# A change to a kernel

A Trainium2 kernel in raw Bass. Each change is traced through the code before it is run; then its result is given, and at the end why.

## The inputs

The reference program's inputs, by name, type and shape:

~~~text
x: float32 [6250, 128]
src: int32 [106250]
dst: int32 [106250]
edge_attr_64: float32 [106250, 64]
L0_gnn_W1: float32 [3, 128, 256]
L0_gnn_b1: float32 [3, 256]
L0_gnn_gamma: float32 [3, 256]
L0_gnn_beta: float32 [3, 256]
L0_gnn_W2: float32 [3, 256, 128]
L0_gnn_b2: float32 [3, 128]
L1_gnn_nw0: float32 [64, 128]
L1_gnn_ew0: float32 [64, 64]
L1_gnn_fnw0: float32 [128, 128]
L1_gnn_fnb0: float32 [128]
L1_gnn_few0: float32 [128, 128]
L1_gnn_feb0: float32 [128]
L1_gnn_g0: float32 [128]
L1_gnn_b0: float32 [128]
L1_gnn_nw1: float32 [64, 128]
L1_gnn_ew1: float32 [64, 128]
L1_gnn_fnw1: float32 [128, 128]
L1_gnn_fnb1: float32 [128]
L1_gnn_few1: float32 [128, 128]
L1_gnn_feb1: float32 [128]
L1_gnn_g1: float32 [128]
L1_gnn_b1: float32 [128]
L1_gnn_nw2: float32 [64, 128]
L1_gnn_ew2: float32 [64, 128]
L1_gnn_fnw2: float32 [128, 128]
L1_gnn_fnb2: float32 [128]
L1_gnn_few2: float32 [128, 128]
L1_gnn_feb2: float32 [128]
L1_gnn_g2: float32 [128]
L1_gnn_b2: float32 [128]
~~~

## The kernel

This version passes the check below. Parts that the changes do not touch are left out, as marked.

~~~python
from contextlib import ExitStack
import concourse.bass as bass
from concourse import mybir
F32, I32, BF16 = mybir.dt.float32, mybir.dt.int32, mybir.dt.bfloat16
U8, F8 = mybir.dt.uint8, mybir.dt.float8e4
ALU = mybir.AluOpType
ACT = mybir.ActivationFunctionType
AX = mybir.AxisListType.X
N, E, D, DE, HID, HALF = 6250, 106250, 128, 64, 256, 64
ROW = D + HALF
L = 3
P = 128
TILE = 125
SPLIT = TILE // 16 * 16
CH = 250
NCH = N // CH
J = 4
GE = P * J
NG = -(-E // GE)
LAST = E - (NG - 1) * GE
W = P // 3
WW = 2 * W
NP = N + WW
GT = NG // 2
RING = 8
NPAIR, SLOTS = NG // 2, RING // 2
EPS_MSG, EPS = 1e-7, 1e-5
# ... lines 28 to 35 left out
PAIRS = 55
GROUP0 = 106
COLS = (NG - GROUP0) * J
NEAR = 39
REACH = COLS + 2 * NEAR
BLOCKS = -(-N // P)
NR = P * BLOCKS
PITCH = 1024
SPAN = 8192
UNIT = 4
# ... lines 46 to 49 left out
    edges = 17 * CH * (c + 1)
# ... lines 51 to 56 left out
    for r, (at, widths) in enumerate(REGIONS):
# ... lines 58 to 63 left out
    for ready, node, least, sparse in sorted(jobs):
# ... lines 65 to 68 left out
LEFT = [j[1] for j in dense_jobs() if j[0] > PAIRS]
MATS = ["nw0", "few1", "fnw0", "fnw1", "fnw2", "nw2", "nw1", "ew0", "ew1", "ew2", "few0_e0", "few0_e1", "few0_h"]
class At:
    def __init__(self, base, off):
        self.base, self.off = base, off
    def __sub__(self, lag):
        return At(self.base, self.off - lag)
    def inside(self, n):
        return self.base is not None or 0 <= self.off < n
    def times(self, m, c=0):
        return self.off * m + c if self.base is None else self.base * m + (self.off * m + c)
# ... lines 80 to 90 left out
def wait(e, sem, i, m=1, c=None):
    v = i.times(m, m if c is None else c)
    if not isinstance(v, int) or v > 0:
        e.wait_ge(sem, v)
def gnn_kernel(nc, a, out):
    with ExitStack() as ctx:
# ... lines 97 to 102 left out
        x_mid = dram("x_mid", [N, D])
# ... lines 104 to 106 left out
        h_table = dram("h_table", [N, ROW])
        h_parts = dram("h_parts", [N + W, 3, ROW], BF16)
        e0_few = dram("e0_few", [NG, P, GE])
        rel_rows = dram("rel_rows", [NG, J, P], BF16)
        xT_all = sb("xT", [P, 2 * NCH * D])
        xT = xT_all[:, 0:N]
        acc = sb("acc", [P, 2, 2 * NCH * D])
        second = acc[:, 1, :]
        x_rows = acc[0:TILE, 0, :].rearrange("p (t d) -> p t d", d=D)
        mid_rows = second[0:TILE, :].rearrange("p (t d) -> p t d", d=D)
        mats = sb("mats", [P, len(MATS) * P])
        lin = {n: mats[:, k * P:(k + 1) * P] for k, n in enumerate(MATS)}
        nw1_pair, ew0_pair, ew1_pair, ew2_pair, few0_h = (lin[n] for n in ("nw1", "ew0", "ew1", "ew2", "few0_h"))
        few0_e = [lin["few0_e0"], lin["few0_e1"]]
        Z0 = sb("Z0", [P, NP])
        Z1, Z2 = acc[:, 0, :], xT_all[:, :]
        ring = sb("ring", [P, RING, J, 320])
        msg = ring[:, :, :, 0:D]
        ex = ring[:, :, :, D:2 * D]
        onehot = sb("onehot", [P, RING, J, P])
        spare = sb("spare", [P, 4, GE])
        onehotT, relb = (spare[0:3 * W, 2 * k:2 * k + 2, :].rearrange("p b q -> p (b q)").bitcast(BF16)
                         .rearrange("p (b q) -> p b q", b=4) for k in range(2))
        window_all = sb("window", [P, RING, ROW], BF16)
        window = window_all[0:3 * W, :, :]
        work = sb("work", [P, 6, GE])
        src_idx = sb("src_idx", [P, NG, J], I32)
        idx_ring = sb("idx_ring", [P, RING, J], I32)
        rel = sb("rel", [P, NG, J])
# ... lines 136 to 142 left out
        row_i, row_f = ([slot[0:GT, 2 * t + h, 0:GE] for h in range(2)] for t in (1, 2))
        relw = [slot[0:GT, 6, h * GE // 2:(h + 1) * GE // 2].bitcast(BF16) for h in range(2)]
        ident = sb("ident", [P, P])
# ... lines 146 to 150 left out
        stat6 = sb("stat6", [P, 2, NCH, 6])
        ends = sb("ends", [1, NHC])
        mv = sb("mv", [P, 3, 2 * NCH])
        rstat = slot[0:TILE, 7, 0:2 * NCH * 6].rearrange("p (t s) -> p t s", s=6)
        sc = sb("sc", [P, 2 * NCH])
        sh = sb("sh", [P, 2 * NCH])
# ... lines 157 to 159 left out
        xmax = sb("xmax", [P, 2 * NCH])
# ... lines 161 to 163 left out
        b1, gam, bet, b2 = params[:, 0:2], params[:, 2:4], params[:, 4:6], params[:, 6:7]
        W1 = params[:, 7:7 + HID]
        W2 = params[:, 7 + HID:7 + 2 * HID].rearrange("p (h m) -> p h m", h=2)
        vecs = sb("vecs", [P, 4 * L])
        numerators = sb("numerators", [P, GE])
        near = [second[:, k * REACH:(k + 1) * REACH] for k in range(5)]
        near_src, near_dst = near[0].bitcast(I32), near[1].bitcast(I32)
        src_f, dst_f, key = near[2:5]
        at = 5 * REACH
# ... lines 173 to 182 left out
        need = second[0:1, at:at + 2 * NG].rearrange("p (k g) -> p k g", k=2)
        ps = [ctx.enter_context(nc.psum_tensor(f"ps{i}", [P, 512], F32)) for i in range(8)]
        def cols(i):
            return bass.ds(i.times(CH), CH) if not isinstance(i.times(CH), int) else slice(i.off * CH, (i.off + 1) * CH)
        def rows_of(t, i):
            v = t.rearrange("(c p k) d -> c p k d", p=TILE, k=2)
            return v[i.off, :, :, :] if i.base is None else v[bass.ds(i.times(1), 1), :, :, :].rearrange("o p k d -> (o p) k d")
        def by_node(v):
            return v.rearrange("p (c k q) -> p c q k", k=2, q=TILE)
        def in_order(v):
            return v.rearrange("p (c q k) -> p c q k", k=2, q=TILE)
# ... lines 194 to 197 left out
        def stores(e, S, names, n):
            for b, name in enumerate(names):
                e.wait_ge(S(name), 32 * len(range(b, n, len(names))))
        def by_sixteens(e, to, of, done, rows=TILE):
            split = rows // 16 * 16
            e.dma_start(to[0:split], of[0:split]).then_inc(done, 16)
            e.dma_start(to[split:rows], of[split:rows]).then_inc(done, 16)
        def begin(e, S):
            e.sem_inc(S("issued"), 1)
        def in_acc(node):
            return node + (WW if node >= CUT else 0)
        phases = []
        general_phases = []
        TABLE = ["table0", "table1", "table2", "table3"]
        def setup_pool(e, S):
# ... lines 213 to 221 left out
            e.iota(ends[:, :], pattern=[[HC, NHC]], base=HC, channel_multiplier=0,
                   allow_small_or_imprecise_dtypes=True).then_inc(S("const"), 1)
            e.memset(Z0[:, :], 0.0).then_inc(S("zeros"), 1)
            e.memset(xT_all[:, N:NP], 0.0).then_inc(S("zeros"), 1)
            e.iota(spread, pattern=[[1, COLS]], base=3 * SPAN, channel_multiplier=0,
                   allow_small_or_imprecise_dtypes=True).then_inc(S("zeros"), 1)
# ... lines 228 to 239 stand in the diff
            then(e.tensor_tensor(iota_t[:, 3:4], iota_t[:, 1:2], iota_t[:, 2:3], ALU.add))
            then(e.tensor_tensor(iota_p[:, :], iota_t[:, 0:1], iota_t[:, 3:4], ALU.add))
            e.wait_ge(S("indices"), 16 * 4)
            for h in range(2):
                e.tensor_copy(row_f[h], row_i[h].bitcast(I32)).then_inc(S("row_f"), 1)
            e.tensor_copy(rel[:, :, :], dst_i).then_inc(S("rel"), 1)
# ... lines 246 to 249 left out
                e.tensor_scalar(relw[h], row_f[h], small[0:GT, h:h + 1], None, ALU.subtract).then_inc(S("relw"), 1)
# ... lines 251 to 258 left out
            e.sem_inc(S("worst"), 1)
# ... lines 260 to 308 left out
        SHIFT = "max_col max_row max_one max_all shift".split()
        def row_stats(e, S, rows, i, t=None):
# ... lines 311 to 317 left out
            def then(ins):
                v[0] += 1
                ins.then_inc(S("scale"), 1)
                e.wait_ge(S("scale"), v[0])
# ... lines 322 to 331 left out
            e.sem_inc(S("var"), 1)
# ... lines 333 to 336 left out
            e.sem_inc(S("norm"), 1)
# ... lines 338 to 352 left out
        def reached(e, sem, n):
            if n > 0:
                e.wait_ge(sem, n)
# ... lines 356 to 420 left out
        def attributes_pe(e, S):
            def step(i):
# ... lines 423 to 432 left out
                if (i - 1).inside(NPAIR):
# ... lines 434 to 443 left out
                    for t in range(2):
                        half = slice(t * HALF, (t + 1) * HALF)
                        e.matmul(ps[2 + t][:, :], few0_e[t][half, :], er0T[b][half, :, :], start=True, stop=True).then_inc(S("few_e0"), 1)
            pipeline(e, NPAIR, SLOTS, SLOTS, 1, step)
        def repeats_pe(e, S):
            for k in range(1, NEAR + 1):
                e.wait_ge(S("hit"), k)
                e.matmul(ps[0][:, 0:COLS], ident_b, same[k % 4][:, k:k + COLS], start=(k == 1), stop=(k == NEAR))
                e.matmul(ps[1][:, 0:COLS], ident_b, same[k % 4][:, 0:COLS], start=(k == 1), stop=(k == NEAR)).then_inc(S("counted"), 1)
# ... lines 453 to 464 stand in the diff
            then(e.tensor_copy(src_f, near_src))
            then(e.tensor_copy(dst_f, near_dst))
            then(e.tensor_scalar(key, dst_f, dst_f[:, 0:1], float(SPAN), ALU.subtract, ALU.mult))
# ... lines 468 to 473 left out
                e.tensor_tensor(same[k % 4][:, 0:n], key[:, NEAR - k:NEAR + COLS], key[:, NEAR:NEAR + n], ALU.is_equal).then_inc(S("hit"), 1)
# ... lines 475 to 499 left out
            e.sem_inc(S("addresses"), 1)
# ... lines 501 to 507 left out
            e.sem_inc(S("bad"), 1)
        def bad_dve(e, S):
            e.wait_ge(S("bad_row"), 1)
            e.tensor_reduce(small[0:1, 22:23], ps[6][0:1, P:2 * P], AX, ALU.max).then_inc(S("worse"), 1)
            e.wait_ge(S("worse"), 1)
            e.tensor_tensor(small[0:1, 10:11], small[0:1, 10:11], small[0:1, 22:23], ALU.max).then_inc(S("worse"), 1)
# ... lines 514 to 517 left out
            e.tensor_copy(columns, iota_w[:, :]).then_inc(S("worse"), 1)
# ... lines 519 to 546 left out
                    e.tensor_tensor(to, to, summed0(k), ALU.add).then_inc(S("agg0"), 1)
            pipeline(e, NPAIR, SLOTS, SLOTS, late, step)
        def setup_phase(again):
            TILES = 2 * NCH
            PART = TILES // 5
            STEP = 4
# ... lines 553 to 590 left out
            def pool(e, S):
                setup_pool(e, S)
                if again:
                    return
                scatters(e, S)
                stores(e, S, TABLE, STEPS)
                e.wait_ge(S("idx"), 1)
                e.wait_ge(S("rel_out"), 32)
                e.wait_ge(S("er"), 1)
                for i in range(SLOTS):
                    pair_gathers(e, S, i)
                scattered(e, S)
            def dve(e, S):
                for k in range(5):
                    e.wait_ge(S(f"x{k}"), 32)
                    for t in range(k * PART, (k + 1) * PART):
# ... lines 607 to 616 stand in the diff
                e.wait_ge(S("xmax"), 5)
                e.tensor_tensor(xmax[0:TILE, :], xmax[0:TILE, :], sc[0:TILE, :], ALU.mult).then_inc(S("xmax"), 1)
                e.wait_ge(S("xmax"), 6)
                e.tensor_tensor(xmax[0:TILE, :], xmax[0:TILE, :], sh[0:TILE, :], ALU.add).then_inc(S("xmax"), 1)
                e.wait_ge(S("xmax"), 7)
# ... lines 622 to 628 stand in the diff
                    attributes_dve(e, S)
            def act(e, S):
                for k in range(5):
                    at = slice(k * PART, (k + 1) * PART)
                    by_sixteens(e, x_rows[:, at, :], a["x"][:, k * PART * D:(k + 1) * PART * D].rearrange("p (t d) -> p t d", d=D), S(f"x{k}"))
                row_roots(e, S)
                if not again:
# ... lines 636 to 639 left out
                    for r in range(len(REGIONS)):
                        for h in range(2):
                            half = NR * PITCH // 2
# ... lines 643 to 645 left out
                for i in range(STEPS + 2):
                    if i < STEPS:
# ... lines 648 to 650 left out
                        for k, t in enumerate(tiles(i)):
                            ins = e.activation(hrow[i % 4][:, k, :], x_rows[:, t, :], ACT.Relu, bias=sh[0:TILE, t:t + 1],
                                               scale=sc[0:TILE, t:t + 1])
# ... lines 654 to 665 left out
            def pe(e, S):
                e.wait_ge(S("const"), 6)
                def turn(i):
# ... lines 669 to 678 left out
                for i in range(4, STEPS):
                    turn(i)
                e.wait_ge(S("worst"), 1)
                e.transpose(ps[0][0:1, 0:P], small[:, 8:9], ident[:, :]).then_inc(S("worst_row"), 1)
                shift_pe(e, S)
                if not again:
                    e.wait_ge(S("xT"), STEPS)
# ... lines 686 to 694 stand in the diff
        def node_general(who, e, S):
            if who == "dve":
                def step(i):
                    q = acc[:, 0, cols(i)]
                    e.reciprocal(q, acc[:, 0, cols(i)]).then_inc(S("quot"), 1)
# ... lines 700 to 732 left out
        def bias(l, k):
            return vecs[:, 4 * l + k:4 * l + k + 1]
# ... lines 735 to 759 left out
        def turn_rows(bank, rows, width=P):
# ... lines 761 to 940 left out
            def hid(h, node):
                return xT_all[:, node:node + CH] if h else acc[:, 0, in_acc(node):in_acc(node) + CH]
# ... lines 943 to 987 left out
            def pool(e, S):
                for i in range(SLOTS if layer == 0 else 0, PAIRS):
                    reached(e, S("sums"), i - SLOTS + 1)
                    e.wait_ge(S("idx"), i + 1)
                    pair_gathers(e, S, i)
            def act(e, S):
                if layer == 0:
                    e.sem_inc(S("idx"), SLOTS)
# ... lines 996 to 1095 left out
                e.tensor_copy(columns, iota_w[:, :]).then_inc(S("zero"), 1)
# ... lines 1097 to 1126 left out
                    e.tensor_tensor(sums[b][:, :, 0:WW], sums[b - 1][:, :, bass.ds(by, WW)], summed(k), ALU.add).then_inc(S("acc"), 1)
# ... lines 1128 to 1213 left out
        def nodes_phase(last, whole):
# ... lines 1215 to 1221 left out
            def hid(h, node):
                if h:
                    return xT_all[:, node:node + CH]
                at = node if whole else in_acc(node)
                return acc[:, 0, at:at + CH]
            def tiles_of(i):
                return slice(2 * i.off, 2 * i.off + 2) if i.base is None else bass.ds(i.times(2), 2)
            def pool(e, S):
                if last:
                    for i in range(NCH):
                        k = At(None, i)
                        if i % 5 == 0:
                            e.wait_ge(S(f"x_in{i // 5}"), 32)
                        wait(e, S("x_new"), k)
                        begin(e, S)
                        e.tensor_tensor(mid_rows[:, tiles_of(k), :], mid_rows[:, tiles_of(k), :], hrow[i % 4],
                                        ALU.add).then_inc(S("rows"), 1)
                    return
                def step(i):
                    wait(e, S("x_new"), i)
                    begin(e, S)
                    e.tensor_copy(xT[:, cols(i)], xc[i.off % 4]).then_inc(S("x_kept"), 1)
                pipeline(e, NCH, 4, 4, 0, step)
# ... lines 1245 to 1250 left out
                    e.tensor_copy(b2_cols, b2.broadcast_to([P, TILE])).then_inc(S("b2_cols"), 1)
                    e.wait_ge(S("b2_rows"), 1)
                    e.tensor_copy(b2_rows[0:TILE, :], ps[7][0:TILE, 0:D]).then_inc(S("b2_kept"), 1)
# ... lines 1254 to 1256 left out
                def then(ins):
                    v[0] += 1
                    ins.then_inc(S("scale"), 1)
                    e.wait_ge(S("scale"), v[0])
# ... lines 1261 to 1264 left out
                e.sem_inc(S("var"), 1)
# ... lines 1266 to 1270 left out
                e.sem_inc(S("norm"), 1)
# ... lines 1272 to 1373 left out
            def sync(e, S):
                if last:
# ... lines 1376 to 1379 left out
                    kept = x_mid.rearrange("(c p k) d -> p c (k d)", p=TILE, k=2)
                    rows = mid_rows.rearrange("p (c k) d -> p c (k d)", k=2)
                    for c in range(0, NCH, 2):
                        to = min(c + 2, NCH)
# ... lines 1384 to 1386 left out
                def step(i):
                    if i.base is None and i.off in SHARED:
                        return
                    wait(e, S("rows"), i)
                    begin(e, S)
                    by_sixteens(e, rows_of(msg_table[0:N, :], i), hrow[i.off % 4], S(TABLE[i.off % 4]))
                for i in range(NCH):
                    step(At(None, i))
                stores(e, S, TABLE, NCH)
# ... lines 1396 to 1404 stand in the diff
            xc = [work[:, 0, b * 256:b * 256 + CH] for b in range(2)]
            x1 = [work[:, 1 + b // 2, b % 2 * 256:b % 2 * 256 + CH] for b in range(4)]
            kept_parts = onehot[0:TILE, :, :, :].rearrange("p s j w -> p (s j w)")
            parts = [kept_parts[:, b * 3 * ROW:(b + 1) * 3 * ROW].bitcast(BF16).rearrange("p (k q d) -> p k q d", k=2, q=3) for b in range(4)]
            rest = [spare[0:TILE, b, 0:2 * ROW].rearrange("p (k d) -> p k d", k=2) for b in range(2)]
            zero = spare[0:W, 2, 0:3 * ROW // 2].bitcast(BF16)
# ... lines 1411 to 1469 left out
                e.tensor_tensor(odd_rel, odd_rel, steps_of_pairs, ALU.subtract).then_inc(S("by_group"), 1)
# ... lines 1471 to 1477 left out
                        e.tensor_scalar(x1[k.off % 4], ps[4][:, 256:256 + CH], bias(0, 2), bias(0, 3), ALU.mult, ALU.add).then_inc(S("x1"), 1)
# ... lines 1479 to 1482 left out
                        e.tensor_copy(in_order(xc[k.off % 2]), by_node(ps[k.off % 2][:, 0:CH])).then_inc(S("xc"), 1)
# ... lines 1484 to 1486 left out
                        e.tensor_scalar(Z0[HALF:P, cols(k)], ps[2 + k.off % 2][HALF:P, 0:CH], 0.0, None, ALU.max).then_inc(S("h0"), 1)
# ... lines 1488 to 1494 left out
                        e.tensor_copy(hrow[b][:, :, 0:D], new[:, :, 0:D]).then_inc(S("few_rows"), 1)
                        e.tensor_scalar(hrow[b][:, :, D:ROW], new[:, :, D:ROW], 0.0, None, ALU.max).then_inc(S("h1_rows"), 1)
# ... lines 1497 to 1500 left out
                        e.tensor_tensor(rest[k.off % 2], hrow[k.off % 4], parts[k.off % 4][:, :, 0, :], ALU.subtract).then_inc(S("rest"), 1)
                pipeline(e, NCH, 4, 12, 8, step)
            def pool(e, S):
                def step(i):
                    b = i.off % 4
                    begin(e, S)
                    e.memset(Z1[0:HALF, cols(i)], 0.0).then_inc(S("z"), 1)
                    e.memset(Z2[:, cols(i)], 0.0).then_inc(S("z"), 1)
                    wait(e, S("rest"), i)
                    wait(e, S(f"lasting_parts{b}"), i, 8, -8 * b)
                    begin(e, S)
                    e.tensor_copy(parts[b][:, :, 1, :], rest[b % 2]).then_inc(S("mid"), 1)
                    wait(e, S("mid"), i)
                    begin(e, S)
                    e.tensor_tensor(parts[b][:, :, 2, :], rest[b % 2], parts[b][:, :, 1, :], ALU.subtract).then_inc(S("low"), 1)
                for i in range(NCH):
                    step(At(None, i))
                e.memset(Z1[0:HALF, N:NP], 0.0).then_inc(S("z"), 1)
                e.memset(Z2[:, N:NP], 0.0).then_inc(S("z"), 1)
                e.wait_ge(S("z"), 2 * NCH + 2)
            def sync(e, S):
                e.wait_ge(S("zero"), 1)
                e.dma_start(h_parts[N:N + W, :, :].rearrange("r k d -> r (k d)"), zero).then_inc(S("zeros"), 16)
                def step(i):
                    if i.inside(NCH):
                        wait(e, S("h1_rows"), i)
                        begin(e, S)
                        by_sixteens(e, rows_of(h_table, i), hrow[i.off % 4], S(TABLE[i.off % 4]))
                    if (i - 1).inside(NCH):
                        k = i - 1
                        b = k.off % 4
                        wait(e, S("low"), k)
                        begin(e, S)
                        by_sixteens(e, rows_of(h_parts[0:N, :, :].rearrange("r q d -> r (q d)"), k),
                                    parts[b].rearrange("p k q d -> p k (q d)"), S(f"lasting_parts{b}"))
                pipeline(e, NCH, 4, 8, 1, step)
                stores(e, S, TABLE, NCH)
                e.wait_ge(S("lasting_mid"), 32 * (NCH // 2 + 1))
                e.wait_ge(S("zeros"), 16)
# ... lines 1540 to 1543 left out
        def edge_layers_phase():
# ... lines 1545 to 1564 left out
            def sync(e, S):
                def step(i):
                    if i.inside(NG):
# ... lines 1568 to 1573 left out
                            parts_stored(e, S)
                        at = bass.ds(i.times(1), 1)
                        src = rel_rows[at, :, :].rearrange("o j p -> o (j p)").broadcast_to([3 * W, GE])
# ... lines 1577 to 1584 stand in the diff
                        begin(e, S)
                        by_sixteens(e, nodes_of(out, c), xm, S("stored"), HALVES)
                    c = chunk(i, 11)
                    if c is not None:
                        wait(e, S("stored"), c, 4, 0)
# ... lines 1590 to 1593 left out
            def pool(e, S):
                def step(i):
                    wait(e, S("turn2"), i - RING)
                    gathers(e, S, i, h_table, rows)
                pipeline(e, NG, RING, RING, 0, step)
            def turn(e, S, i, bank, c0, out_rows, w0):
                s = i.off % RING
                for j in range(J):
                    e.matmul(bank[:, j * P:(j + 1) * P], ring[:, s, j, c0:c0 + P], ident[:, :], is_transpose=True,
                             start=(j == 0), stop=False, skip_group_check=True)
                return e.matmul(bank[0:out_rows, :], window[:, s, w0:w0 + out_rows], onehotT[:, s % 4, :], start=False, stop=True,
                                skip_group_check=True)
            def pe(e, S):
                def step(i):
# ... lines 1608 to 1614 stand in the diff
                    if (i - 1).inside(NG):
                        k = i - 1
                        wait(e, S("A"), k)
                        wait(e, S("e1"), k - 1)
# ... lines 1619 to 1716 left out
            def dve(e, S):
# ... lines 1718 to 1722 left out
                def step(i):
# ... lines 1724 to 1727 left out
                    if (i - 8).inside(NG):
                        k = i - 8
                        w = window_start(e, k)
                        wait(e, S("sums"), k)
                        wait(e, S("agg"), k - 1, 2)
                        for half, Z in ((slice(0, HALF), Z1), (slice(HALF, P), Z2)):
                            place = Z[half, bass.ds(w, W)]
                            e.tensor_tensor(place, place, ps[7][half, 0:W], ALU.add).then_inc(S("agg"), 1)
# ... lines 1736 to 1742 stand in the diff
                        wait(e, S("turn2"), k)
                        wait(e, S("few1"), k - 2)
# ... lines 1745 to 1748 left out
                        e.tensor_scalar(y, y, bias(1, 2), bias(1, 3), ALU.mult, ALU.add).then_inc(S("x2"), RING)
# ... lines 1750 to 1752 left out
                        e.tensor_scalar(z, z, bias(2, 2), bias(2, 3), ALU.mult, ALU.add).then_inc(S("x3"), RING)
# ... lines 1754 to 1765 left out
                        e.tensor_tensor(parts[k.off % 2][2], left, parts[k.off % 2][1], ALU.subtract).then_inc(S("low"), 1)
                    if (i - 5).inside(NG):
                        k = i - 5
                        wait(e, S("high"), k)
                        wait(e, S("low"), k - 1)
                        e.tensor_tensor(left, ring[:, k.off % RING, :, ROW:ROW + D], parts[k.off % 2][0],
# ... lines 1772 to 1778 stand in the diff
                parts_stored(e, S)
                edge_layers_general()("sync", e, S)
            general["sync"] = general_sync
            return (("edge layers", names, dict(sync=sync, pool=pool, act=act, pe=pe, dve=dve)),
                    ("general edge layers", ["issued"] + ALL, general))
        def output_phase(whole):
# ... lines 1785 to 1846 left out
            def dve(e, S):
                def step(i):
                    if i < len(left):
                        width = left[i][1]
                        t = y[i % 2][:, 0:width]
                        e.wait_ge(S("y"), i + 1)
                        e.tensor_scalar(t, t, bias(1, 2), bias(1, 3), ALU.mult, ALU.add).then_inc(S("x2"), 1)
                    if 0 <= i - 2 < len(left):
                        k = i - 2
                        t = z[k % 2][:, 0:left[k][1]]
                        e.wait_ge(S("z"), k + 1)
                        e.tensor_scalar(t, t, bias(2, 2), bias(2, 3), ALU.mult, ALU.add).then_inc(S("x3"), 1)
                    if 0 <= i - 3 < len(left):
                        k = i - 3
                        rows = left[k][1] // 2
                        e.wait_ge(S("turn"), k + 1)
                        e.wait_ge(S(f"mid{k % 3}"), 32 * (k // 3 + 1))
                        e.tensor_tensor(xm[k % 3][0:rows, :], xm[k % 3][0:rows, :], ps[6 + k % 2][0:rows, 0:2 * D], ALU.add).then_inc(S("out"), 1)
                for i in range(len(left) + 3):
                    step(i)
            def sync(e, S):
                def load(k):
                    at, width = left[k]
                    by_sixteens(e, xm[k % 3], rows_at(x_mid, at, width), S(f"mid{k % 3}"), width // 2)
                for k in range(3):
                    load(k)
                for k in range(len(left)):
                    at, width = left[k]
                    e.wait_ge(S("out"), k + 1)
                    begin(e, S)
                    by_sixteens(e, rows_at(out, at, width), xm[k % 3], S(f"stored{k % 3}"), width // 2)
                    if k + 3 < len(left):
                        e.wait_ge(S(f"stored{k % 3}"), 32 * (k // 3 + 1))
                        load(k + 3)
                for b in range(3):
# ... lines 1882 to 1888 stand in the diff
        shared = [[sem(f"phase{turn}_sem{k}") for k in range(max(len(used) for _, used, _ in (phases + general_phases)[turn::2]))]
                  for turn in range(2)]
        gather_sems = {}
        def names_of(used, turn, again):
            def S(name):
                if name.startswith(("gather", "lasting")):
                    name = name + "_again" if again else name
                    if name not in gather_sems:
                        gather_sems[name] = sem(name)
                    return gather_sems[name]
                return shared[turn][used.index(name)]
            return S
        block = ctx.enter_context(nc.Block())
        def program(e, who):
# ... lines 1903 to 1909 left out
            done = []
            def run(list_of_phases, again):
                for name, used, parts in list_of_phases:
                    if who == "sync" and done:
                        last, turn = done[-1]
# ... lines 1915 to 2000 left out
~~~

## The check

Each version is built for the chip and then run in the instruction-level simulator with its race detector on. The run must end, and the outputs must be finite and agree with the reference within bounds. A version can fail by a data race, a semaphore race, a deadlock, NaN or inf, wrong values, a read of memory that it has not written, or a refusal by the build. The simulator fills memory that was never written with NaN and refuses most reads of bytes that still belong to an earlier tile.

## Change 1, to the kernel above

~~~diff
--- before.py
+++ after.py
@@ -228,12 +228,11 @@
             e.wait_ge(S("zeros"), 3)
         odd_rel = rel[:, :, :].rearrange("p (t k) j -> p t k j", k=2)[:, :, 1, :]
         steps_of_pairs = pair_step[:, :].rearrange("p (t o) -> p t o", o=1).broadcast_to([P, NPAIR, J])
-        def setup_dve(e, S):
+        def setup_dve(e, S, done):
             def then(ins):
+                done[0] += 1
                 ins.then_inc(S("v"), 1)
-                then.n += 1
-                e.wait_ge(S("v"), then.n)
-            then.n = 0
+                e.wait_ge(S("v"), done[0])
             e.wait_ge(S("const"), 6)
             then(e.tensor_scalar(iota_t[:, 1:2], iota_t[:, 0:1], float(W), -float(W), ALU.is_ge, ALU.mult))
             then(e.tensor_scalar(iota_t[:, 2:3], iota_t[:, 0:1], 2.0 * W, -float(W), ALU.is_ge, ALU.mult))
@@ -453,12 +452,11 @@
         def bad_pe(e, S):
             e.wait_ge(S("bad"), 1)
             e.transpose(ps[6][0:1, P:2 * P], small[:, 19:20], ident[:, :]).then_inc(S("bad_row"), 1)
-        def addresses_dve(e, S):
-            done = [0]
+        def addresses_dve(e, S, done):
             def then(ins):
                 done[0] += 1
-                ins.then_inc(S("address"), 1)
-                e.wait_ge(S("address"), done[0])
+                ins.then_inc(S("v"), 1)
+                e.wait_ge(S("v"), done[0])
             later, earlier = ps[0][:, 0:COLS], ps[1][:, 0:COLS]
             e.wait_ge(S("near"), 32)
             then(e.tensor_copy(ident_b, ident[:, :]))
@@ -607,10 +605,11 @@
                         e.bn_stats(rstat[:, t, :], x_rows[:, t, :]).then_inc(S("stats"), 1)
                 e.wait_ge(S("stats"), TILES)
                 row_scales(e, S)
+                done = [0]
                 e.wait_ge(S("const"), 6)
                 e.wait_ge(S("zeros"), 3)
                 if not again:
-                    addresses_dve(e, S)
+                    addresses_dve(e, S, done)
                 for k in range(5):
                     at = slice(k * PART, (k + 1) * PART)
                     e.tensor_reduce(xmax[0:TILE, at], x_rows[:, at, :], AX, ALU.max).then_inc(S("xmax"), 1)
@@ -622,7 +621,7 @@
                 e.memset(small[:, 11:12], 0.0).then_inc(S("xmax"), 1)
                 e.wait_ge(S("xmax"), 8)
                 e.tensor_reduce(small[0:TILE, 11:12], xmax[0:TILE, :], AX, ALU.max).then_inc(S("max_col"), 1)
-                setup_dve(e, S)
+                setup_dve(e, S, done)
                 shift_rest(e, S)
                 if not again:
                     bad_dve(e, S)
@@ -686,9 +685,11 @@
                     bad_pe(e, S)
                     e.wait_ge(S("weights"), 16)
                     attributes_pe(e, S)
-            names = ("zeros need near rest_rows indices starts src weights vecs row_f rel relw rel_out const worst worst_row v x0 x1 x2 x3 x4 xmax "
-                     "stats var root scale norm h turn xT idx zero_fill addresses address hit counted bad bad_row worse issued e0 e0T er erT onehot sums agg0 "
-                     "few_e0 term ea0 ea1 ea2 ea3 term_out0 term_out1").split() + TABLE + SHIFT
+            names = ("zeros need near indices starts src weights vecs row_f rel relw rel_out const worst worst_row v x0 x1 x2 x3 x4 "
+                     "xmax stats var root scale norm h turn xT").split() + TABLE + SHIFT
+            if not again:
+                names += ("rest_rows idx zero_fill addresses hit counted bad bad_row worse issued e0 e0T er erT onehot sums agg0 "
+                          "few_e0 term ea0 ea1 ea2 ea3 term_out0 term_out1").split()
             return ("setup", names, dict(sync=sync, pool=pool, act=act, pe=pe, dve=dve))
         phases.append(setup_phase(False))
         general_phases.append(setup_phase(True))
@@ -1396,9 +1397,12 @@
             names = "W1 hid issued x_in0 x_in1 x_in2 x_in3 x_in4 b2_cols b2_rows b2_kept with_b2 row_stats x_new x_kept stats scale var root norm W2 turn cmax hr rows".split() + TABLE + SHIFT
             return ("nodes", names, dict(sync=sync, pool=pool, act=act, pe=pe, dve=dve))
         for layer in range(L):
-            for made in (edges_phase(layer), [nodes_phase(layer == L - 1, whole) for whole in (False, True)]):
-                phases.append(made[0])
-                general_phases.append(made[1])
+            edges, edges_again = edges_phase(layer)
+            phases.append(edges)
+            general_phases.append(edges_again)
+            if layer < L - 1:
+                phases.append(nodes_phase(False, False))
+            general_phases.append(nodes_phase(layer == L - 1, True))
         def hidden_phase():
             nrow = [ring[0:TILE, 4 + b, 2, 0:2 * D].rearrange("p (k d) -> p k d", k=2) for b in range(4)]
             hrow = [ring[0:TILE, 4 + b, 0:2, 0:ROW] for b in range(4)]
@@ -1577,8 +1581,8 @@
                         e.dma_start(relb[:, i.off % 4, :], src).then_inc(S(f"rel{i.off % 4}"), 16)
                         w = e.value_load(starts[0:1, at], min_val=0, max_val=N - 1)
                         for q in range(3):
-                            e.dma_start(window[q * W:(q + 1) * W, s, :], h_parts[bass.ds(w, W), q, :]).then_inc(S(f"window{s}"), 16)
-                        e.dma_start(X1[s], e0_few[at, :, :].rearrange("o p q -> (o p) q")).then_inc(S(f"term{s}"), 16)
+                            e.dma_start(window[q * W:(q + 1) * W, s, :], h_parts[bass.ds(w, W), q, :]).then_inc(S(f"loaded{s}"), 16)
+                        e.dma_start(X1[s], e0_few[at, :, :].rearrange("o p q -> (o p) q")).then_inc(S(f"loaded{s}"), 16)
                     c = chunk(i, 18)
                     if c is not None:
                         wait(e, S("out"), c, 1, RING)
@@ -1608,7 +1612,7 @@
                     if i.inside(NG):
                         s = i.off % RING
                         gathered(e, S, i)
-                        wait(e, S(f"window{s}"), i, 6, 48 - 6 * s)
+                        wait(e, S(f"loaded{s}"), i, 8, 64 - 8 * s)
                         wait(e, S("one_hotT"), i)
                         wait(e, S("X1"), i - 1)
                         turn(e, S, i, ps[0], 0, P, 0).then_inc(S("turn1"), 1)
@@ -1736,7 +1740,7 @@
                     if i.inside(NG):
                         s = i.off % RING
                         wait(e, S("turn1"), i)
-                        wait(e, S(f"term{s}"), i, 2, 16 - 2 * s)
+                        wait(e, S(f"loaded{s}"), i, 8, 64 - 8 * s)
                         e.tensor_tensor(X1[s], X1[s], ps[0][:, :], ALU.add).then_inc(S("X1"), 1)
                     if (i - 2).inside(NG):
                         k = i - 2
@@ -1772,7 +1776,7 @@
                                         ALU.subtract).then_inc(S("left"), 1)
                 pipeline(e, NG, RING, 4 * RING, 8, step)
             names = ["issued", "idx", "high", "left", "mid", "low", "sums", "one_hotT", "onehot", "X1", "X2", "turn1", "turn2", "few1", "A", "C",
-                     "ew1", "ew2", "e1", "e2", "agg", "fnw1", "nw2", "fnw2", "turn3", "y", "h2", "z", "x2", "x3", "out", "mid_in", "stored"] + [f"{n}{s}" for n in ("window", "term") for s in range(RING)] + \
+                     "ew1", "ew2", "e1", "e2", "agg", "fnw1", "nw2", "fnw2", "turn3", "y", "h2", "z", "x2", "x3", "out", "mid_in", "stored"] + [f"loaded{s}" for s in range(RING)] + \
                     [f"rel{s}" for s in range(4)]
             general = general_part(edge_layers_general())
             def general_sync(e, S):
@@ -1882,7 +1886,265 @@
                     e.wait_ge(S(f"stored{b}"), 32 * len(range(b, len(left), 3)))
             names = "issued fnw1 nw2 fnw2 turn y h2 z x2 x3 out mid0 mid1 mid2 stored0 stored1 stored2".split()
             return ("output", names, dict(sync=sync, act=act, pe=pe, dve=dve))
-        for made in ((hidden_phase(),) * 2, edge_layers_phase(), [output_phase(whole) for whole in (False, True)]):
+        def final_nodes_phase():
+            LAG = 3
+            hr = [work[:, b, 0:2 * CH].rearrange("p (h n) -> p h n", h=2) for b in range(4)]
+            to_add = [work[0:TILE, 4 + b // 2, b % 2 * 256:b % 2 * 256 + 2 * D].rearrange("p (k d) -> p k d", k=2) for b in range(4)]
+            b2_cols, b2_rows = (spare[:, 3, k * P:k * P + n] for k, n in ((0, TILE), (1, D)))
+            nrow = [ring[0:TILE, 4 + b, 2, 0:2 * D].rearrange("p (k d) -> p k d", k=2) for b in range(4)]
+            hrow = [ring[0:TILE, 4 + b, 0:2, 0:ROW] for b in range(4)]
+            xc = [ring[:, b, 1, 0:CH] for b in range(2)]
+            x1 = [ring[:, b, 2, 0:CH] for b in range(4)]
+            kept_parts = onehot[0:TILE, :, :, :].rearrange("p s j w -> p (s j w)")
+            parts = [kept_parts[:, b * 3 * ROW:(b + 1) * 3 * ROW].bitcast(BF16).rearrange("p (k q d) -> p k q d", k=2, q=3) for b in range(4)]
+            rest = [spare[0:TILE, b, 0:2 * ROW].rearrange("p (k d) -> p k d", k=2) for b in range(2)]
+            zero = spare[0:W, 2, 0:3 * ROW // 2].bitcast(BF16)
+            rows_stat = stat6[0:TILE, :, :, :].rearrange("p h c s -> p (h c) s")
+            rows_mv = mv[0:TILE, 0:2, :].rearrange("p k t -> p (k t)").rearrange("p (t s) -> p t s", s=2)
+            rows_sc, rows_sh = xmax[0:TILE, :], mv[0:TILE, 2, :]
+            def hid(h, node):
+                at = in_acc(node)
+                return xT_all[:, node:node + CH] if h else acc[:, 0, at:at + CH]
+            def of(c, n=CH):
+                return slice(c * n, (c + 1) * n)
+            def out_of_W2(c):
+                return ps[c % 4 // 2][0:TILE, c % 2 * 256:c % 2 * 256 + 2 * D]
+            def half(bank, k):
+                return ps[bank][:, k % 2 * 256:k % 2 * 256 + CH]
+            def pe(e, S):
+                for n, node in enumerate(LEFT):
+                    if n >= 5:
+                        e.wait_ge(S("hid"), n - 4)
+                    for h in range(2):
+                        ins = e.matmul(ps[n % 5][:, h * 256:h * 256 + CH], W1[:, h * P:(h + 1) * P], hid(0, node), start=True, stop=True)
+                    ins.then_inc(S("W1"), 1)
+                e.wait_ge(S("b2_cols"), 1)
+                e.matmul(ps[7][0:TILE, 0:D], b2_cols, ident[:, :], start=True, stop=True).then_inc(S("b2_rows"), 1)
+                for i in range(NCH + LAG + 5):
+                    if i < NCH:
+                        if i == 0:
+                            e.wait_ge(S("hid"), len(LEFT))
+                        e.wait_ge(S("hr"), i + 1)
+                        reached(e, S("with_b2"), i - 3)
+                        for t in range(2):
+                            for h in range(2):
+                                ins = e.matmul(out_of_W2(i)[:, t * D:(t + 1) * D], hr[i % 4][:, h, t:CH:2], W2[:, h, :],
+                                               start=(h == 0), stop=(h == 1))
+                        ins.then_inc(S("W2"), 1)
+                    k = i - LAG - 1
+                    if 0 <= k < NCH:
+                        e.wait_ge(S("n"), k + 1)
+                        reached(e, S("xc"), k - 1)
+                        for t in range(2):
+                            ins = e.transpose(half(2, k)[:, t * TILE:(t + 1) * TILE], nrow[k % 4][:, t, :], ident[0:TILE, 0:TILE])
+                        ins.then_inc(S("n_turn"), 1)
+                    k = i - LAG - 2
+                    if 0 <= k < NCH:
+                        e.wait_ge(S("xc"), k + 1)
+                        reached(e, S("h0"), k - 1)
+                        e.matmul(half(3, k), lin["nw0"][:, :], xc[k % 2], start=True, stop=True).then_inc(S("nw0"), 1)
+                    k = i - LAG - 3
+                    if 0 <= k < NCH:
+                        e.wait_ge(S("h0"), k + 1)
+                        reached(e, S("x1"), k)
+                        e.matmul(ps[4][:, 0:CH], lin["fnw0"][:, :], Z0[:, of(k)], start=True, stop=True).then_inc(S("fnw0"), 1)
+                    k = i - LAG - 5
+                    if 0 <= k < NCH:
+                        e.wait_ge(S("x1"), k + 1)
+                        reached(e, S("h1"), k)
+                        e.matmul(ps[5][:, 0:CH], nw1_pair[:, :], x1[k % 4], start=True, stop=True).then_inc(S("nw1"), 1)
+                        reached(e, S("h1_rows"), k - 1)
+                        for t in range(2):
+                            to = ps[6 + k % 2][0:TILE, t * ROW:(t + 1) * ROW]
+                            e.matmul(to[:, 0:D], Z0[:, k * CH + t:(k + 1) * CH:2], few0_h[:, :], start=True, stop=True)
+                            ins = e.matmul(to[:, D:ROW], x1[k % 4][:, t:CH:2], nw1_pair[:, 0:HALF], start=True, stop=True)
+                        ins.then_inc(S("by_node"), 1)
+            def act(e, S):
+                for n, node in enumerate(LEFT):
+                    e.wait_ge(S("W1"), n + 1)
+                    for h in range(2):
+                        ins = e.activation(hid(h, node), ps[n % 5][:, h * 256:h * 256 + CH], ACT.Identity, bias=b1[:, h:h + 1])
+                    ins.then_inc(S("hid"), 1)
+                e.wait_ge(S("var"), 1)
+                e.activation(sc[:, 0:2], sc[:, 0:2], ACT.Sqrt).then_inc(S("root"), 1)
+                e.wait_ge(S("norm"), 1)
+                for i in range(NCH + LAG + 7):
+                    if i < NCH:
+                        reached(e, S("W2"), i - 3)
+                        for h in range(2):
+                            ins = e.activation(hr[i % 4][:, h, :], hid(h, i * CH), ACT.Relu, bias=sh[:, h:h + 1], scale=sc[:, h:h + 1])
+                        ins.then_inc(S("hr"), 1)
+                    k = i - 2
+                    if 0 <= k < NCH:
+                        e.wait_ge(S("row_var"), k + 1)
+                        e.activation(rows_sc[:, 2 * k:2 * k + 2], rows_sc[:, 2 * k:2 * k + 2], ACT.Sqrt).then_inc(S("row_root"), 1)
+                    k = i - LAG
+                    if 0 <= k < NCH:
+                        e.wait_ge(S("row_norm"), k + 1)
+                        reached(e, S("n_turn"), k - 3)
+                        for t in range(2):
+                            q = 2 * k + t
+                            ins = e.activation(nrow[k % 4][:, t, :], mid_rows[:, q, :], ACT.Relu, bias=rows_sh[:, q:q + 1], scale=rows_sc[:, q:q + 1])
+                        ins.then_inc(S("n"), 1)
+                    k = i - LAG - 3
+                    if 0 <= k < NCH:
+                        e.wait_ge(S("fnw0"), k + 1)
+                        e.activation(ps[4][:, 256:256 + CH], ps[4][:, 0:CH], ACT.Relu, bias=bias(0, 0)).then_inc(S("y"), 1)
+                    k = i - LAG - 5
+                    if 0 <= k < NCH:
+                        e.wait_ge(S("nw1"), k + 1)
+                        e.wait_ge(S("z"), 2 * k + 2)
+                        e.activation(Z1[HALF:P, of(k)], ps[5][HALF:P, 0:CH], ACT.Relu).then_inc(S("h1"), 1)
+                    k = i - LAG - 7
+                    if 0 <= k < NCH:
+                        b = k % 4
+                        e.wait_ge(S("few_rows"), k + 1)
+                        e.wait_ge(S("h1_rows"), k + 1)
+                        reached(e, S(f"lasting_parts{b}"), 32 * (k // 4))
+                        e.activation(parts[b][:, :, 0, :], hrow[b], ACT.Copy).then_inc(S("high"), 1)
+            def dve(e, S):
+                for n, node in enumerate(LEFT):
+                    e.wait_ge(S("hid"), n + 1)
+                    for h in range(2):
+                        e.bn_stats(stat6[:, h, node // CH, :], hid(h, node)).then_inc(S("stats"), 1)
+                e.memset(zero, 0.0).then_inc(S("zero"), 1)
+                e.tensor_tensor(odd_rel, odd_rel, steps_of_pairs, ALU.subtract).then_inc(S("by_group"), 1)
+                e.tensor_copy(b2_cols, b2.broadcast_to([P, TILE])).then_inc(S("b2_cols"), 1)
+                e.wait_ge(S("b2_rows"), 1)
+                e.tensor_copy(b2_rows[0:TILE, :], ps[7][0:TILE, 0:D]).then_inc(S("b2_kept"), 1)
+                e.wait_ge(S("b2_kept"), 1)
+                e.wait_ge(S("stats"), 2 * len(LEFT))
+                v = [0]
+                def then(ins):
+                    v[0] += 1
+                    ins.then_inc(S("scale"), 1)
+                    e.wait_ge(S("scale"), v[0])
+                for h in range(2):
+                    then(e.bn_aggr(mv[:, h, 0:2], stat6[:, h, :, :].rearrange("p c s -> p (c s)")))
+                mean, var = (mv[:, 0:2, k] for k in range(2))
+                then(e.tensor_scalar(sc[:, 0:2], var, EPS, None, ALU.add))
+                e.sem_inc(S("var"), 1)
+                e.wait_ge(S("root"), 1)
+                then(e.reciprocal(sc[:, 0:2], sc[:, 0:2]))
+                then(e.tensor_tensor(sc[:, 0:2], sc[:, 0:2], gam[:, :], ALU.mult))
+                then(e.tensor_tensor(sh[:, 0:2], mean, sc[:, 0:2], ALU.mult))
+                then(e.tensor_tensor(sh[:, 0:2], bet[:, :], sh[:, 0:2], ALU.subtract))
+                e.sem_inc(S("norm"), 1)
+                e.wait_ge(S("by_group"), 1)
+                for i in range(NCH + LAG + 7):
+                    if i < NCH:
+                        e.wait_ge(S("W2"), i + 1)
+                        e.tensor_tensor(to_add[i % 4], out_of_W2(i).rearrange("p (k d) -> p k d", k=2),
+                                        b2_rows[0:TILE, :].rearrange("p (o d) -> p o d", o=1).broadcast_to([TILE, 2, D]),
+                                        ALU.add).then_inc(S("with_b2"), 1)
+                    k = i - LAG - 4
+                    if 0 <= k < NCH:
+                        e.wait_ge(S("y"), k + 1)
+                        reached(e, S("by_node"), k - 3)
+                        e.tensor_scalar(x1[k % 4], ps[4][:, 256:256 + CH], bias(0, 2), bias(0, 3), ALU.mult, ALU.add).then_inc(S("x1"), 1)
+                    if i < NCH:
+                        if i % 5 == 0:
+                            e.wait_ge(S(f"x_in{i // 5}"), 32)
+                        e.wait_ge(S("with_b2"), i + 1)
+                        rows = mid_rows[:, 2 * i:2 * i + 2, :]
+                        e.scalar_tensor_tensor(out=rows, in0=to_add[i % 4], scalar=0.0, in1=rows, op0=ALU.max, op1=ALU.add).then_inc(S("rows"), 1)
+                    k = i - LAG - 1
+                    if 0 <= k < NCH:
+                        e.wait_ge(S("n_turn"), k + 1)
+                        reached(e, S("nw0"), k - 1)
+                        e.tensor_copy(in_order(xc[k % 2]), by_node(half(2, k))).then_inc(S("xc"), 1)
+                    k = i - 2
+                    if 0 <= k < NCH:
+                        e.wait_ge(S("row_root"), k + 1)
+                        e.reciprocal(rows_sc[:, 2 * k:2 * k + 2], rows_sc[:, 2 * k:2 * k + 2]).then_inc(S("row_scale"), 1)
+                    k = i - 1
+                    if 0 <= k < NCH:
+                        e.wait_ge(S("rows"), k + 1)
+                        for t in range(2):
+                            e.bn_stats(rows_stat[:, 2 * k + t, :], mid_rows[:, 2 * k + t, :]).then_inc(S("row_stats"), 1)
+                    k = i - LAG - 2
+                    if 0 <= k < NCH:
+                        e.wait_ge(S("nw0"), k + 1)
+                        e.tensor_scalar(Z0[HALF:P, of(k)], half(3, k)[HALF:P], 0.0, None, ALU.max).then_inc(S("h0"), 1)
+                    k = i - 1
+                    if 0 <= k < NCH:
+                        e.wait_ge(S("row_stats"), 2 * k + 2)
+                        for t in range(2):
+                            e.bn_aggr(rows_mv[:, 2 * k + t, :], rows_stat[:, 2 * k + t, :]).then_inc(S("row_aggr"), 1)
+                    k = i - 2
+                    if 0 <= k < NCH:
+                        q = slice(2 * k, 2 * k + 2)
+                        e.wait_ge(S("row_scale"), k + 1)
+                        e.scalar_tensor_tensor(out=rows_sh[:, q], in0=rows_mv[:, q, 0], scalar=-1.0, in1=rows_sc[:, q], op0=ALU.mult,
+                                               op1=ALU.mult).then_inc(S("row_norm"), 1)
+                    k = i - LAG - 6
+                    if 0 <= k < NCH:
+                        b = k % 4
+                        e.wait_ge(S("by_node"), k + 1)
+                        reached(e, S(TABLE[b]), 32 * (k // 4))
+                        reached(e, S("rest"), k - 3)
+                        new = ps[6 + k % 2][0:TILE, 0:2 * ROW].rearrange("p (k d) -> p k d", k=2)
+                        e.tensor_copy(hrow[b][:, :, 0:D], new[:, :, 0:D]).then_inc(S("few_rows"), 1)
+                        e.tensor_scalar(hrow[b][:, :, D:ROW], new[:, :, D:ROW], 0.0, None, ALU.max).then_inc(S("h1_rows"), 1)
+                    k = i - 1
+                    if 0 <= k < NCH:
+                        q = slice(2 * k, 2 * k + 2)
+                        e.wait_ge(S("row_aggr"), 2 * k + 2)
+                        e.tensor_scalar(rows_sc[:, q], rows_mv[:, q, 1], EPS, None, ALU.add).then_inc(S("row_var"), 1)
+            def pool(e, S):
+                for k in range(NCH):
+                    b = k % 4
+                    e.wait_ge(S("W2"), k + 1)
+                    e.memset(Z1[0:HALF, of(k)], 0.0).then_inc(S("z"), 1)
+                    e.memset(Z2[:, of(k)], 0.0).then_inc(S("z"), 1)
+                    j = k - 4
+                    if j >= 0:
+                        split_rows(e, S, j)
+                for j in range(NCH - 4, NCH):
+                    split_rows(e, S, j)
+                e.wait_ge(S("h1"), NCH)
+                e.memset(Z1[0:HALF, N:NP], 0.0).then_inc(S("z"), 1)
+                e.memset(Z2[:, N:NP], 0.0).then_inc(S("z"), 1)
+                e.wait_ge(S("z"), 2 * NCH + 2)
+            def split_rows(e, S, j):
+                b = j % 4
+                e.wait_ge(S("high"), j + 1)
+                e.tensor_tensor(rest[j % 2], hrow[b], parts[b][:, :, 0, :], ALU.subtract).then_inc(S("rest"), 1)
+                e.wait_ge(S("rest"), j + 1)
+                e.tensor_copy(parts[b][:, :, 1, :], rest[j % 2]).then_inc(S("mid"), 1)
+                e.wait_ge(S("mid"), j + 1)
+                e.tensor_tensor(parts[b][:, :, 2, :], rest[j % 2], parts[b][:, :, 1, :], ALU.subtract).then_inc(S("low"), 1)
+            def sync(e, S):
+                for k in range(5):
+                    at = slice(10 * k, 10 * (k + 1))
+                    by_sixteens(e, mid_rows[:, at, :], a["x"][:, 10 * k * D:10 * (k + 1) * D].rearrange("p (t d) -> p t d", d=D), S(f"x_in{k}"))
+                e.wait_ge(S("zero"), 1)
+                e.dma_start(h_parts[N:N + W, :, :].rearrange("r k d -> r (k d)"), zero).then_inc(S("zeros"), 16)
+                kept = x_mid.rearrange("(c p k) d -> p c (k d)", p=TILE, k=2)
+                rows = mid_rows.rearrange("p (c k) d -> p c (k d)", k=2)
+                for i in range(NCH + LAG + 8):
+                    if i < NCH and (i % 2 == 1 or i == NCH - 1):
+                        c = i - i % 2
+                        e.wait_ge(S("rows"), i + 1)
+                        by_sixteens(e, kept[:, c:i + 1, :], rows[:, c:i + 1, :], S("lasting_mid"))
+                    k = i - LAG - 6
+                    if 0 <= k < NCH:
+                        e.wait_ge(S("h1_rows"), k + 1)
+                        by_sixteens(e, rows_of(h_table, At(None, k)), hrow[k % 4], S(TABLE[k % 4]))
+                    k = i - LAG - 7
+                    if 0 <= k < NCH:
+                        b = k % 4
+                        e.wait_ge(S("low"), k + 1)
+                        by_sixteens(e, rows_of(h_parts[0:N, :, :].rearrange("r q d -> r (q d)"), At(None, k)),
+                                    parts[b].rearrange("p k q d -> p k (q d)"), S(f"lasting_parts{b}"))
+                stores(e, S, TABLE, NCH)
+                e.wait_ge(S("lasting_mid"), 32 * (NCH // 2 + 1))
+                e.wait_ge(S("zeros"), 16)
+            names = ("W1 hid stats b2_cols b2_rows b2_kept scale var root norm by_group zero zeros x_in0 x_in1 x_in2 x_in3 x_in4 "
+                     "hr W2 with_b2 rows row_stats row_aggr row_var row_root row_scale row_norm n n_turn xc nw0 h0 fnw0 y x1 nw1 h1 "
+                     "by_node few_rows h1_rows high rest mid low z").split() + TABLE
+            return ("final nodes", names, dict(sync=sync, pool=pool, act=act, pe=pe, dve=dve))
+        for made in ((final_nodes_phase(), hidden_phase()), edge_layers_phase(), [output_phase(whole) for whole in (False, True)]):
             phases.append(made[0])
             general_phases.append(made[1])
         bar = sem("bar")
~~~

### Trace

1. Hunks in order.
   - `setup_dve` and `addresses_dve` share one counter `done` on semaphore `v`; `address` disappears.
   - Setup's `names` is shortened when `again`.
   - `phases` drops the last `nodes_phase(…, False)`; `general_phases` keeps all of its own.
   - `window{s}` and `term{s}` merge into `loaded{s}`, 4 DMAs per slot.
   - `final_nodes_phase` is new and replaces last-nodes plus hidden in `phases`. It uses ps0 to ps7, work, ring, spare, onehot, stat6, mv, xmax, acc, xT_all, Z0.

2. Counter `v`. `done = [0]` is set in setup's `dve`; `addresses_dve` raises it to some n, and `setup_dve` goes on from n+1. Each `then` increments and waits the same number on the one engine. With `again`, the count starts at 0. No printed line of another engine waits on `v`; the hidden lines cannot be read. The printed uses agree.

3. Names and semaphores. There are now 9 fast phases (setup, 5 of edges/nodes, final, edge layers, output) and 10 general. Does parity still match? `(phases + general_phases)[turn::2]` is formed from the lists themselves, so edge layers moves to turn 1 and general setup to index 9, turn 1. The trimmed names bear on exactly that pool. Every printed setup use of a dropped name is under `not again`, as `pool` returns and `bad_dve` is guarded; the hidden lines 636 to 665 are not visible. In the new phase every `S(...)` name was looked up in its list: 46 plus TABLE, 50 in all, and `lasting_*` goes through `gather_sems`. None is missing.

4. `loaded{s}`. Three windows and one X1 give 4·16 = 64 per use. The wait is `8, 64 - 8 * s`: i=0 gives 64; i=7, s=7 gives 56+64-56 = 64; i=8 gives 128; i=15, s=7 gives 120+8 = 128. Only the full total is awaited; the Trainium skill's DMA page warns that when DMAs in flight share a semaphore, the early completions of one can fill the count awaited for another. PE's `turn1` follows that wait, so DVE's copy of it is met already. The line reusing the slot is hidden, but its window must outlive `turn2`, later than both waits.

5. Memory layout. `hr` is work 0..3, 500 of 512 columns; `to_add` is work 4..5, two 256-column halves. ring slots 0..3 hold xc (j=1) and x1 (j=2); slots 4..7 hold hrow (j=0,1) and nrow (j=2, 256 of 320). spare: rest in 0 and 1 (384 of 512), zero in 2 (288), b2_cols 0..125 and b2_rows 128..256 in 3. parts end at 4·576 = 2304 of 4096. No overlap. `rows_mv` reuses mv after the `then` chain has consumed mean and var; stat6 is likewise consumed by `bn_aggr` first. xmax takes rows_sc, so sc and sh survive for ACT.

6. Hidden values against zeroing. Can Pool's `Z1[0:HALF, of(k)]` erase unread `hid(0, …)`? From CUT on, chunk k lies at kCH+84 to kCH+334. The memset covers kCH to kCH+250: the tail of chunk k-1 and the head of chunk k. `e.wait_ge(S("W2"), k + 1)` follows `hr(k)`. Chunk k+1 begins at kCH+334. The tail N:NP is cleared after `h1` reaches 25. ACT's write of `Z1[HALF:P, of(k)]` waits `z >= 2k+2`, so it too is after `hr(k)`. DVE's bn_stats of LEFT precede `norm`, hence every `hr`.

7. Pipeline order, step i. PE: W2(i), turn(i-4), nw0(i-5), fnw0(i-6), nw1 and by_node(i-8). ACT: hr(i), root(i-2), n(i-3), y(i-6), h1(i-8), high(i-10). DVE: b2(i), x1(i-7), rows(i), xc(i-4), recip(i-2), stats(i-1), h0(i-5), aggr(i-1), norm(i-2), rows out(i-9), var(i-1).
   Middle trip i=12. DVE x1(5) needs y(5), ACT step 11; that needs fnw0(5), PE step 11, which needs h0(5) (DVE 10) and x1(4) (DVE 11). DVE recip(10) needs root(10), ACT 12, from var(10), DVE 11. DVE xc(8) needs turn(8), PE 12, from n(8), ACT 11. Pool memset(3), before h1(3) in ACT 11, sits behind split_rows(-1), so nothing. For memset(10), split_rows(5) needs high(5), ACT 15, while h1(10) is ACT 18. Every edge points back.
   Last trips: PE ends at i=32 (by_node 24), ACT at 34 (high 24), DVE at 34 (rows out 24 at 33), sync at 35 (low 24 at 34). No cycle.

8. Buffer reuse. hr[i%4] is rewritten after W2 ≥ i-3; x1[k%4] after by_node ≥ k-3; xc after nw0 ≥ k-1; nrow after n_turn ≥ k-3; hrow after TABLE 32·(k//4) and rest ≥ k-3; parts after lasting_parts 32·(k//4), from which Pool inherits order through `high`. rest[j%2] is Pool against Pool on the same partitions; `mid(j-1)`, issued after low(j-2), is awaited before rest(j), and the queue is FIFO. lasting_mid: i=1,3,…,23 and 24 give 13 stores, 416 = 32·(25//2+1).

9. PSUM. Banks 4 and 5 are serialised: fnw0(k) waits x1 ≥ k, nw1(k) waits h1 ≥ k. ps[6+k%2] needs 384 columns, and chunk k waits h1_rows ≥ k-1. Bank 0 holds W2 chunks 0 and 1 in halves: W2(1) is written with only `with_b2` ≥ -2 required, so PE can write columns 256..511 while DVE reads 0..255 of the same bank. Banks 2 and 3 do likewise (`half(2, k)` waits xc ≥ k-1, so chunk k-1 may be under read). The bytes are disjoint, and `start=True` clears bits only of groups already closed. The Trainium skill's PSUM page says a different address in the same bank and quadrant still collides on the chip. No printed wait orders these pairs. Whether the check's detector tests banks or bytes does not show in the printed lines; this remains the one open risk.

10. Operands and values. W2: lhsT `hr[:, h, t:CH:2]` [128,125] and rhs [128,128] give node 2q+t, matching `(c p k)`. b2 rows: the broadcast column through ident gives b2[d] in every row. Row norm: sc = 1/sqrt(var+EPS), sh = -mean·sc. One PSUM input at most per DVE instruction; Pool touches SBUF only. odd_rel is shifted once per run. x_in is awaited at i = 0,5,…,20 before `rows`. Each new read has a named writer.

11. Weighing. Addresses, counts, deadlock and values close. The riskiest new access is PE writing half a bank while DVE reads the other half; its bytes are kept apart by `c % 2 * 256` and reuse by `reached(e, S("with_b2"), i - 3)`, which closes the byte race but not the bank. The forecast leans to a pass, with a PSUM bank conflict as the likeliest failure.

Verdict before the run: it passes the check (chance of passing: 62 in 100).

### Result

The version failed with a data race.

~~~text
PsumBankConflict: PSUM bank conflict (core 0): DVE READ(ps0) and the earlier PE WRITE(ps0) both use PSUM bank 0, partitions 0-31, and nothing orders them: the earlier instruction is PE instruction #9987 and engine DVE is only synchronized with PE instructions through #9983.
Prior Instruction I-26461 :  PE Matmult out=[dt.float32@ps0_set+384:[[512, 125], [1, 128]]] in=[dt.float32@params_set+391:[[519, 128], [1, 128]], dt.float32@work_set+763:[[3072, 128], [2, 125]]] start_tensor_calc=False stop_tensor_calc=True tile_size=(128, 128) tile_position=(0, 0)  update:S[phase0_sem19]++1
Current Instruction I-40226 : DVE TensorTensor wait:S[phase0_sem19]>=1 out=[dt.float32@work_set+2048:[[3072, 125], [1, 256]]] in=[dt.float32@ps0_set:[[512, 125], [1, 256]], dt.float32@spare_set+1664:[[2048, 125], [0, 2], [1, 128]]] op=AluOpType.add  update:S[phase0_sem20]++1
~~~

## Trying a fix

Step 9 found it: PE #9987 is `W2(1)` at `ps0_set+384`, DVE is synchronized only through #9983, the end of `W2(0)`, and nothing orders the bank. Chunks need alternate banks with `with_b2` at `i - 1`; banks 2 and 3 need `xc` and `h0` at `k`.

~~~diff
--- before.py
+++ after.py
@@ -1909,5 +1909,5 @@
                 return slice(c * n, (c + 1) * n)
             def out_of_W2(c):
-                return ps[c % 4 // 2][0:TILE, c % 2 * 256:c % 2 * 256 + 2 * D]
+                return ps[c % 2][0:TILE, 0:2 * D]
             def half(bank, k):
                 return ps[bank][:, k % 2 * 256:k % 2 * 256 + CH]
@@ -1926,5 +1926,5 @@
                             e.wait_ge(S("hid"), len(LEFT))
                         e.wait_ge(S("hr"), i + 1)
-                        reached(e, S("with_b2"), i - 3)
+                        reached(e, S("with_b2"), i - 1)
                         for t in range(2):
                             for h in range(2):
@@ -1935,5 +1935,5 @@
                     if 0 <= k < NCH:
                         e.wait_ge(S("n"), k + 1)
-                        reached(e, S("xc"), k - 1)
+                        reached(e, S("xc"), k)
                         for t in range(2):
                             ins = e.transpose(half(2, k)[:, t * TILE:(t + 1) * TILE], nrow[k % 4][:, t, :], ident[0:TILE, 0:TILE])
@@ -1942,5 +1942,5 @@
                     if 0 <= k < NCH:
                         e.wait_ge(S("xc"), k + 1)
-                        reached(e, S("h0"), k - 1)
+                        reached(e, S("h0"), k)
                         e.matmul(half(3, k), lin["nw0"][:, :], xc[k % 2], start=True, stop=True).then_inc(S("nw0"), 1)
                     k = i - LAG - 3
~~~

`W2(i)` now writes a bank whose last reader, chunk i-2, has finished, while DVE reads the other bank. Banks 2 and 3 have no read open when PE writes them. At PE step i the new waits need DVE work of steps i-2 and i-1, so no cycle forms. Banks 4 to 7 were already serialised. What remains is a second fault later in the new phase or in the merged `loaded{s}` counts, behind hidden lines. Chance of passing: 82 in 100.

The patched version passed the check.

The run confirms the pass for banks 0 to 3 together; the waits on `xc` and `h0` were not tested alone, and the patched version was not run on a chip. The patch cures the fault. It gives up PE filling one half of a bank while DVE reads the other. In banks 2 and 3 the halves of `half(bank, k)` stay but are no longer needed.

## Why change 1 failed

The Trainium skill's PSUM page decides the case: two engines on one bank and quadrant need an order, even at disjoint columns. Before the change the hidden phase's printed DVE reads of `ps[k.off % 2]` and `ps[2 + k.off % 2]` kept one chunk per bank. A chip would be exposed too: that page measures `PSUM_COLLISION`, status 1004 and wrong reads when accesses overlap in time. The overlap is possible, not certain.

The trace in hindsight. Step 9 found the very pair, cited the rule that such columns still collide and wrote "No printed wait orders these pairs". It then left the matter as an "open risk" because the detector's granularity did not show. But the check as stated fails a version for a data race, and the rule just cited makes two engines' unordered accesses to one bank and quadrant a hazard whatever their columns; that was reason to forecast a failure. Step 11 weighed it down to "closes the byte race but not the bank" and still forecast a pass.

Step 8 recorded buffer reuse by bytes only, which was enough for the SBUF buffers it lists. Step 3's count of names is right: the printed list has 46 before TABLE and 50 with it. Step 7's order of trips is borne out by the patched version, which keeps the same trips and passed; the failing run stopped at the first chunk and says little about it. One slip there changes nothing: in Pool's loop `memset(3)` comes after `split_rows(-2)`, not `split_rows(-1)`, and neither call is made.

To carry over. When a change lets two engines use parts of one PSUM bank, check that a wait orders their accesses, one way or the other, wherever both touch the same 32-partition quadrant; disjoint columns do not settle it.
